# A change to a kernel

A Trainium2 kernel in Tile for eight cores. Each change is traced through the code before it is run; then its result is given, and at the end why.

## The kernel

This version passes the check below. Lines that stand in the diff are not repeated here, as marked.

~~~python
import concourse.bass as bass
import concourse.tile as tile
from concourse import mybir
F32 = mybir.dt.float32
BF16 = mybir.dt.bfloat16
AF = mybir.ActivationFunctionType
OP = mybir.AluOpType
AX = mybir.AxisListType
PSUM = bass.MemoryType.PSUM
P = 128
D = 256
H = 16
HD = 16
E = 8
F = 512
C = 128
EPS = 1e-5
def input_shard_spec():
    ax = ("core_a", "core_b", "hbm")
    return {"x": (ax, None, None), "ctx_1024": (ax, None, None)}
def kernel(tc, ins, outs):
    nc = tc.nc
# ... lines 23 to 28 stand in the diff
        act = st.enter_context(tc.tile_pool(name="act", bufs=1))
# ... lines 30 to 59 stand in the diff
            u_ = ctile(wpool, [P, 2, F], BF16, f"wu{e}")
            d_ = ctile(wpool, [P, 4, D], BF16, f"wd{e}")
            nc.sync.dma_start(out=g_[:], in_=ins["L0_ffn_kernel_gating_EDF"][e].rearrange("(k p) f -> p k f", p=P))
            nc.sync.dma_start(out=u_[:], in_=ins["L0_ffn_kernel_up_EDF"][e].rearrange("(k p) f -> p k f", p=P))
            nc.sync.dma_start(out=d_[:], in_=ins["L0_ffn_kernel_down_EFD"][e].rearrange("(k p) d -> p k d", p=P))
# ... lines 65 to 267 stand in the diff
                    for j in range(2):
# ... lines 269 to 312 stand in the diff
            cc.remote_dma_broadcast_einops(every[:], mine[:].rearrange("p b j d -> p (b j d)"), remote_sem=recv,
                                           repeat="R p f -> S p R f")
            cc.wait_inc(recv, 16, acquire=[every[:]])
        ov = out.rearrange("(r b) (p j) d -> b p r (j d)", b=2, j=2)
        for b in range(2):
            nc.sync.dma_start(out=ov[b], in_=every[:].rearrange("p r (b f) -> b p r f", b=2)[b])
~~~

## The check

Each version is built for the chip and then run in the instruction-level simulator with its race detector on. The run must end, and the outputs must be finite and agree with the reference within bounds. A version can fail by a data race, a semaphore race, a deadlock, NaN or inf, wrong values, a read of memory that it has not written, or a refusal by the build. The simulator fills memory that was never written with NaN and refuses most reads of bytes that still belong to an earlier tile. Tile gives a tile its slot at its first write; tiles of one tag take their slots in the order in which the code first writes them, while other ready work may be reordered; a deadlock over slots is found when the kernel is built.

## Change 1, to the kernel above

~~~diff
--- before.py
+++ after.py
@@ -23,6 +23,10 @@
     x, ctx = ins["x"], ins["ctx_1024"]
     out = outs[0]
     from contextlib import ExitStack
+    I32 = mybir.dt.int32
+    U32 = mybir.dt.uint32
+    F16 = mybir.dt.float16
+    ET = mybir.EngineType
     with ExitStack() as st:
         const = st.enter_context(tc.tile_pool(name="const", bufs=1))
         wpool = st.enter_context(tc.tile_pool(name="wpool", bufs=1))
@@ -30,30 +34,44 @@
         work = st.enter_context(tc.tile_pool(name="work", bufs=2))
         ps_s = st.enter_context(tc.tile_pool(name="ps_s", bufs=2, space=PSUM))
         ps_o = st.enter_context(tc.tile_pool(name="ps_o", bufs=1, space=PSUM))
-        ps_m = st.enter_context(tc.tile_pool(name="ps_m", bufs=1, space=PSUM))
+        ps_m = st.enter_context(tc.tile_pool(name="ps_m", bufs=2, space=PSUM))
         def ctile(pool, shape, dt, name):
             return pool.tile(shape, dt, name=name, tag=name)
+        def wtile(shape, dt, name, bufs=2):
+            return work.tile(shape, dt, name=name, tag=name, bufs=bufs)
+        def psum_m(shape, dt):
+            return ps_m.tile(shape, dt, name="pm", tag="m")
+        def psum_s(shape, dt=F32):
+            return ps_s.tile(shape, dt, name="sc", tag="sc")
+        def psum_o(shape=(P, 2, 512)):
+            return ps_o.tile(list(shape), F32, name="po", tag="po")
         xt = ctile(act, [P, 2, 2, D], BF16, "xt")
         ct = ctile(act, [P, 2, 2, D], BF16, "ct")
-        for b in range(2):
+        brow = ctile(const, [2, H, 32], BF16, "brow")
+        gt = ctile(const, [P, 2], BF16, "gt")
+        bvb = ctile(const, [P, D], BF16, "bvb")
+        wr = ctile(const, [P, 2, E], BF16, "wr")
+        w_in = {n: ctile(wpool, [P, 2, D], BF16, "raw" + n) for n in ("Wk", "Wq", "Wv")}
+        nc.vector.memset(brow[:], 0.0)
+        def ldw(n):
+            nc.scalar.dma_start(out=w_in[n][:], in_=ins["L0_xattn_" + n].rearrange("(k p) d -> p k d", p=P))
+        def ldx(b):
             nc.sync.dma_start(out=xt[:, b], in_=x[b].rearrange("(p j) d -> p j d", j=2))
+        def ldc(b):
             nc.sync.dma_start(out=ct[:, b], in_=ctx[b].rearrange("(p j) d -> p j d", j=2))
-        w_in = {}
-        for n in ("Wk", "Wq", "Wv"):
-            t = ctile(wpool, [P, 2, D], BF16, "raw" + n)
-            nc.scalar.dma_start(out=t[:], in_=ins["L0_xattn_" + n].rearrange("(k p) d -> p k d", p=P))
-            w_in[n] = t
-        brow = ctile(const, [2, H, 32], BF16, "brow")
-        nc.vector.memset(brow[:], 0.0)
-        nc.gpsimd.dma_start(out=brow[0:1, :, 0:HD], in_=ins["L0_xattn_bq"].rearrange("(o h i) -> o h i", o=1, h=H))
-        nc.gpsimd.dma_start(out=brow[1:2, :, 0:HD], in_=ins["L0_xattn_bk"].rearrange("(o h i) -> o h i", o=1, h=H))
-        bvb = ctile(const, [P, D], BF16, "bvb")
-        nc.gpsimd.dma_start(out=bvb[:], in_=ins["L0_xattn_bv"][:].partition_broadcast(P))
-        gt = ctile(const, [P, 2], BF16, "gt")
-        nc.gpsimd.dma_start(out=gt[:, 0:1], in_=ins["g_xattn"][:].partition_broadcast(P))
-        nc.gpsimd.dma_start(out=gt[:, 1:2], in_=ins["g_ffn"][:].partition_broadcast(P))
-        wr = ctile(const, [P, 2, E], BF16, "wr")
-        nc.gpsimd.dma_start(out=wr[:], in_=ins["L0_ffn_router_kernel_DE"].rearrange("(k p) e -> p k e", p=P))
+        ldx(0)
+        ldw("Wk")
+        ldc(0)
+        ldw("Wq")
+        nc.sync.dma_start(out=brow[0:1, :, 0:HD], in_=ins["L0_xattn_bq"].rearrange("(o h i) -> o h i", o=1, h=H))
+        nc.sync.dma_start(out=brow[1:2, :, 0:HD], in_=ins["L0_xattn_bk"].rearrange("(o h i) -> o h i", o=1, h=H))
+        ldw("Wv")
+        nc.sync.dma_start(out=gt[:, 0:1], in_=ins["g_xattn"][:].partition_broadcast(P))
+        ldx(1)
+        ldc(1)
+        nc.sync.dma_start(out=bvb[:], in_=ins["L0_xattn_bv"][:].partition_broadcast(P))
+        nc.sync.dma_start(out=gt[:, 1:2], in_=ins["g_ffn"][:].partition_broadcast(P))
+        nc.sync.dma_start(out=wr[:], in_=ins["L0_ffn_router_kernel_DE"].rearrange("(k p) e -> p k e", p=P))
         wg, wu, wd = [], [], []
         for e in range(E):
             g_ = ctile(wpool, [P, 2, F], BF16, f"wg{e}")
@@ -65,203 +83,248 @@
             wg.append(g_)
             wu.append(u_)
             wd.append(d_)
+        wqp = ctile(wpool, [P, 2, H, 32], BF16, "wqp")
+        wkp = ctile(wpool, [P, 2, H, 32], BF16, "wkp")
+        wvT = ctile(wpool, [P, 2, D], BF16, "wvT")
+        nc.vector.memset(wkp[:], 0.0)
+        nc.vector.memset(wqp[:], 0.0)
+        dume = ctile(const, [P, 1], F32, "dume")
+        nc.vector.memset(dume[:], 0.0)
+        nc.scalar.activation(dume[:], dume[:], AF.Exp)
         ident = ctile(const, [P, P], BF16, "ident")
         nc.gpsimd.memset(ident[:], 0.0)
         nc.gpsimd.affine_select(out=ident[:], in_=ident[:], compare_op=OP.not_equal, fill=1.0, base=0,
                                 pattern=[[-1, P]], channel_multiplier=1)
-        triu = ctile(const, [P, P], BF16, "triu")
-        nc.gpsimd.memset(triu[:], 1.0)
-        nc.gpsimd.affine_select(out=triu[:], in_=triu[:], compare_op=OP.is_gt, fill=0.0, base=0,
-                                pattern=[[1, P]], channel_multiplier=-1)
-        ones = ctile(const, [P, P], BF16, "ones")
-        nc.vector.memset(ones[:], 1.0)
-        iotac = ctile(const, [P, C], BF16, "iotac")
-        nc.gpsimd.iota(iotac[:], pattern=[[1, C]], base=0, channel_multiplier=0,
-                       allow_small_or_imprecise_dtypes=True)
         mhalf = ctile(const, [P, 2], F32, "mhalf")
         nc.gpsimd.memset(mhalf[:], -0.5)
+        va = ctile(act, [P, 2, 2, H, HD + 1], BF16, "va")
+        nc.gpsimd.memset(va[:, :, :, :, HD:HD + 1], 1.0)
         tg = ctile(const, [P, 2], F32, "tg")
-        nc.scalar.activation(tg[:], gt[:], AF.Tanh)
-        def layernorm(src_tiles, n, tagp):
-            mv = work.tile([P, n, 2], F32, name="mv", tag="mv" + tagp)
-            for i, s in enumerate(src_tiles):
-                bs = work.tile([P, 6], F32, name="bs", tag="bs")
-                nc.vector.bn_stats(out=bs[:], in_=s)
-                nc.vector.bn_aggr(out=mv[:, i, :], in_=bs[:])
-            ve = work.tile([P, n], F32, name="ve", tag="ve" + tagp)
+        def layernorm(srcs, tagp):
+            n = len(srcs)
+            mv = wtile([P, n, 2], F32, "mv" + tagp)
+            bs = wtile([P, n, 6], F32, "bs" + tagp)
+            for i, s in enumerate(srcs):
+                nc.vector.bn_stats(out=bs[:, i], in_=s)
+                nc.vector.bn_aggr(out=mv[:, i, :], in_=bs[:, i])
+            ve = wtile([P, n], F32, "ve" + tagp)
             nc.vector.tensor_scalar(out=ve[:], in0=mv[:, :, 1], scalar1=EPS, scalar2=None, op0=OP.add)
-            rs = work.tile([P, n], F32, name="rs", tag="rs" + tagp)
+            rs = wtile([P, n], F32, "rs" + tagp)
             nc.gpsimd.tensor_tensor(out=rs[:], in0=ve[:], in1=mhalf[:, 0:n], op=OP.pow)
             return mv, rs
-        def psum_m(shape, dt, tag="m", bufs=2):
-            return ps_m.tile(shape, dt, name="pm", tag=tag, bufs=bufs)
-        wqp = ctile(wpool, [P, 2, H, 32], BF16, "wqp")
-        wkp = ctile(wpool, [P, 2, H, 32], BF16, "wkp")
-        wvT = ctile(wpool, [P, 2, D], BF16, "wvT")
-        nc.gpsimd.memset(wqp[:], 0.0)
-        nc.gpsimd.memset(wkp[:], 0.0)
-        for n, dst in (("Wk", wkp), ("Wq", wqp), ("Wv", wvT)):
+        bqk = ctile(const, [P, 4, 2], F32, "bqk")
+        cT = ctile(act, [P, 2, 4, P], BF16, "cT")
+        xnT = ctile(act, [P, 2, 4, P], BF16, "xnT")
+        qT = ctile(act, [P, 2, 4, 2 * P], BF16, "qT")
+        kT = ctile(act, [P, 2, 4, 2 * P], BF16, "kT")
+        def w_transposes(n, dst, ev):
             pt = psum_m([P, 2, D], BF16)
             for dk in range(2):
                 for ek in range(2):
                     nc.tensor.transpose(out=pt[:, dk, ek * P:(ek + 1) * P],
                                         in_=w_in[n][:, ek, dk * P:(dk + 1) * P], identity=ident[:])
             if n == "Wv":
-                nc.vector.tensor_copy(out=dst[:], in_=pt[:])
+                ev(out=dst[:], in_=pt[:])
             else:
-                nc.vector.tensor_copy(out=dst[:, :, :, 0:HD], in_=pt[:].rearrange("p k (h i) -> p k h i", h=H))
+                ev(out=dst[:, :, :, 0:HD], in_=pt[:].rearrange("p k (h i) -> p k h i", h=H))
+        def xpose(src, b, dst, ev):
+            pt = psum_m([P, 2, 2, P], BF16)
+            for j in range(2):
+                for dk in range(2):
+                    nc.tensor.transpose(out=pt[:, dk, j], in_=src[:, j, dk * P:(dk + 1) * P], identity=ident[:])
+            ev(out=dst[:, :, 2 * b:2 * b + 2], in_=pt[:])
+        def proj(b, dst, wp, src, bi, alloc, ng, engs):
+            for g0 in range(0, 4, ng):
+                pp = alloc([P, ng, 2 * P], F32)
+                for gg in range(ng):
+                    g = g0 + gg
+                    for dk in range(2):
+                        nc.tensor.matmul(pp[:, gg], lhsT=wp[:, dk, 4 * g:4 * g + 4].rearrange("p h i -> p (h i)"),
+                                         rhs=src[:, dk, 2 * b:2 * b + 2].rearrange("p j t -> p (j t)"),
+                                         start=(dk == 0), stop=(dk == 1))
+                for gg in range(ng):
+                    g = g0 + gg
+                    if engs[g] == "v":
+                        nc.vector.tensor_scalar(out=dst[:, b, g], in0=pp[:, gg], scalar1=bqk[:, g, bi:bi + 1],
+                                                scalar2=None, op0=OP.add)
+                    else:
+                        nc.scalar.activation(dst[:, b, g], pp[:, gg], AF.Identity, bias=bqk[:, g, bi:bi + 1])
+        def ln1(b):
+            mv, rs = layernorm([xt[:, b, j] for j in range(2)], "1")
+            xn = wtile([P, 2, D], BF16, "xn")
+            for j in range(2):
+                nc.vector.tensor_scalar(out=xn[:, j], in0=xt[:, b, j], scalar1=mv[:, j, 0:1],
+                                        scalar2=rs[:, j:j + 1], op0=OP.subtract, op1=OP.mult)
+            return xn
+        def vproj(b):
+            pv = psum_m([P, 2, D], F32)
+            for j in range(2):
+                for dk in range(2):
+                    nc.tensor.matmul(pv[:, j], lhsT=cT[:, dk, 2 * b + j], rhs=wvT[:, dk],
+                                     start=(dk == 0), stop=(dk == 1))
+            nc.vector.tensor_scalar(out=va[:, b, :, :, 0:HD], in0=pv[:].rearrange("p j (h i) -> p j h i", h=H),
+                                    scalar1=tg[:, 0:1], scalar2=None, op0=OP.mult)
+        vcopy = nc.vector.tensor_copy
+        def acopy(out, in_):
+            nc.scalar.copy(out=out, in_=in_)
+        xn0 = ln1(0)
+        w_transposes("Wk", wkp, acopy)
+        xpose(ct[:, 0], 0, cT, acopy)
+        w_transposes("Wq", wqp, vcopy)
         pb = psum_m([P, 4, 2], BF16)
         for g in range(4):
             nc.tensor.transpose(out=pb[:, g, :], in_=brow[:, 4 * g:4 * g + 4, :].rearrange("o h i -> o (h i)"),
                                 identity=ident[0:2, 0:2])
-        bqk = ctile(const, [P, 4, 2], F32, "bqk")
-        nc.vector.tensor_copy(out=bqk[:], in_=pb[:])
-        xnT = ctile(act, [P, 2, 4, P], BF16, "xnT")
-        cT = ctile(act, [P, 2, 4, P], BF16, "cT")
-        qT = ctile(act, [P, 2, 4, 2 * P], BF16, "qT")
-        kT = ctile(act, [P, 2, 4, 2 * P], BF16, "kT")
-        va = ctile(act, [P, 2, 2, H, HD + 1], BF16, "va")
-        nc.gpsimd.memset(va[:, :, :, :, HD:HD + 1], 1.0)
-        for b in range(2):
-            mv, rs = layernorm([xt[:, b, j] for j in range(2)], 2, "1")
-            xn = work.tile([P, 2, D], BF16, name="xn", tag="xn")
-            for j in range(2):
-                nc.vector.tensor_scalar(out=xn[:, j], in0=xt[:, b, j], scalar1=mv[:, j, 0:1],
-                                        scalar2=rs[:, j:j + 1], op0=OP.subtract, op1=OP.mult)
-            pt = psum_m([P, 2, 2, P], BF16)
-            for j in range(2):
-                for dk in range(2):
-                    nc.tensor.transpose(out=pt[:, dk, j], in_=ct[:, b, j, dk * P:(dk + 1) * P], identity=ident[:])
-            nc.vector.tensor_copy(out=cT[:, :, 2 * b:2 * b + 2], in_=pt[:])
-            pt = psum_m([P, 2, 2, P], BF16)
-            for j in range(2):
-                for dk in range(2):
-                    nc.tensor.transpose(out=pt[:, dk, j], in_=xn[:, j, dk * P:(dk + 1) * P], identity=ident[:])
-            nc.scalar.copy(out=xnT[:, :, 2 * b:2 * b + 2], in_=pt[:])
-            for (dst, wp, src, bi) in ((kT, wkp, cT, 1), (qT, wqp, xnT, 0)):
-                for g2 in range(2):
-                    pp = psum_m([P, 2, 2 * P], F32)
-                    for gg in range(2):
-                        g = g2 * 2 + gg
-                        for dk in range(2):
-                            nc.tensor.matmul(pp[:, gg], lhsT=wp[:, dk, 4 * g:4 * g + 4].rearrange("p h i -> p (h i)"),
-                                             rhs=src[:, dk, 2 * b:2 * b + 2].rearrange("p j t -> p (j t)"),
-                                             start=(dk == 0), stop=(dk == 1))
-                    for gg in range(2):
-                        g = g2 * 2 + gg
-                        if bi == 1:
-                            nc.vector.tensor_scalar(out=dst[:, b, g], in0=pp[:, gg], scalar1=bqk[:, g, bi:bi + 1],
-                                                    scalar2=None, op0=OP.add)
-                        else:
-                            nc.scalar.activation(dst[:, b, g], pp[:, gg], AF.Identity, bias=bqk[:, g, bi:bi + 1])
-            pv = psum_m([P, 2, D], F32)
-            for j in range(2):
-                for dk in range(2):
-                    nc.tensor.matmul(pv[:, j], lhsT=cT[:, dk, 2 * b + j], rhs=wvT[:, dk],
-                                     start=(dk == 0), stop=(dk == 1))
-            nc.vector.tensor_copy(out=va[:, b, :, :, 0:HD], in_=pv[:].rearrange("p j (h i) -> p j h i", h=H))
-        tbv = ctile(const, [P, D], F32, "tbv")
-        nc.vector.tensor_scalar(out=tbv[:], in0=bvb[:], scalar1=tg[:, 0:1], scalar2=None, op0=OP.mult)
-        xb = ctile(act, [P, 2, 2, D], F32, "xb")
-        for b in range(2):
-            for j in range(2):
-                nc.gpsimd.tensor_tensor(out=xb[:, b, j], in0=xt[:, b, j], in1=tbv[:], op=OP.add)
+        vcopy(out=bqk[:], in_=pb[:])
+        xpose(xn0, 0, xnT, vcopy)
+        proj(0, kT, wkp, cT, 1, psum_s, 4, "svvv")
+        proj(0, qT, wqp, xnT, 0, psum_s, 4, "vsss")
+        w_transposes("Wv", wvT, vcopy)
+        nc.scalar.activation(tg[:, 0:1], gt[:, 0:1], AF.Tanh)
+        vproj(0)
         x1 = ctile(act, [P, 2, 2, D], F32, "x1")
         mine = ctile(act, [P, 2, 2, D], BF16, "mine")
+        xb = ctile(act, [P, 2, 2, D], F32, "xb")
         def attention(b):
-            po = [ps_o.tile([P, H, HD + 1], F32, name=f"po{j}", tag=f"po{j}") for j in range(2)]
+            po = psum_o()
+            pov = po[:, :, 0:H * (HD + 1)].rearrange("p j (h i) -> p j h i", h=H)
             for hp in range(8):
                 g, hh = divmod(hp * 2, 4)
-                sc = ps_s.tile([P, 2, 2, 2 * P], F32, name="sc", tag="sc")
+                sc = psum_s([P, 2, 2, 2 * P])
                 for kt in range(2):
                     for i in range(2):
                         r = 32 * (hh + i)
                         nc.tensor.matmul(sc[:, i, kt], lhsT=kT[r:r + 32, b, g, kt * P:(kt + 1) * P],
                                          rhs=qT[r:r + 32, b, g, :], start=True, stop=True)
-                pr = work.tile([P, 2, 2, 2 * P], BF16, name="pr", tag="pr", bufs=3)
+                pr = wtile([P, 2, 2, 2 * P], BF16, "pr", 3)
                 nc.scalar.activation(pr[:], sc[:], AF.Exp, scale=0.25)
                 for i in range(2):
                     h = hp * 2 + i
                     for j in range(2):
                         for kt in range(2):
-                            nc.tensor.matmul(po[j][:, h], lhsT=pr[:, i, kt, j * P:(j + 1) * P], rhs=va[:, b, kt, h],
+                            nc.tensor.matmul(pov[:, j, h], lhsT=pr[:, i, kt, j * P:(j + 1) * P], rhs=va[:, b, kt, h],
                                              start=(kt == 0), stop=(kt == 1))
-            for j in range(2):
-                rl = work.tile([P, H], F32, name="rl", tag="rl")
-                nc.vector.reciprocal(out=rl[:], in_=po[j][:, :, HD])
-                nc.vector.tensor_scalar(out=rl[:], in0=rl[:], scalar1=tg[:, 0:1], scalar2=None, op0=OP.mult)
-                at = work.tile([P, H, HD], F32, name="at", tag="at")
-                nc.vector.tensor_tensor(out=at[:], in0=po[j][:, :, 0:HD],
-                                        in1=rl[:].unsqueeze(2).to_broadcast([P, H, HD]), op=OP.mult)
-                nc.vector.tensor_tensor(out=x1[:, b, j], in0=at[:].rearrange("p h i -> p (h i)"), in1=xb[:, b, j],
-                                        op=OP.add)
-        def moe(b):
-            mv, rs = layernorm([x1[:, b, j] for j in range(2)], 2, "2")
-            hi = work.tile([P, 2, D], BF16, name="hi", tag="hi")
-            lo = work.tile([P, 2, D], BF16, name="lo", tag="lo")
-            xf = work.tile([P, 2, D], F32, name="xf", tag="xf")
-            for j in range(2):
-                nc.vector.tensor_scalar(out=xf[:, j], in0=x1[:, b, j], scalar1=mv[:, j, 0:1],
+            rl = wtile([P, 2, H], F32, "rl")
+            nc.vector.reciprocal(out=rl[:], in_=pov[:, :, :, HD])
+            at = wtile([P, 2, H, HD], F32, "at")
+            nc.vector.tensor_tensor(out=at[:], in0=pov[:, :, :, 0:HD],
+                                    in1=rl[:].unsqueeze(3).to_broadcast([P, 2, H, HD]), op=OP.mult)
+            nc.vector.tensor_tensor(out=x1[:, b], in0=at[:].rearrange("p j h i -> p j (h i)"), in1=xb[:, b],
+                                    op=OP.add)
+        attention(0)
+        tbv = ctile(const, [P, D], F32, "tbv")
+        nc.gpsimd.tensor_scalar(out=tbv[:], in0=bvb[:], scalar1=tg[:, 0:1], scalar2=None, op0=OP.mult)
+        for b in range(2):
+            for j in range(2):
+                nc.gpsimd.tensor_tensor(out=xb[:, b, j], in0=xt[:, b, j], in1=tbv[:], op=OP.add)
+        xn1 = ln1(1)
+        xpose(ct[:, 1], 1, cT, vcopy)
+        xpose(xn1, 1, xnT, vcopy)
+        proj(1, kT, wkp, cT, 1, psum_m, 2, "vvvv")
+        proj(1, qT, wqp, xnT, 0, psum_m, 2, "vvvv")
+        vproj(1)
+        identf = ctile(const, [P, P], F32, "identf")
+        nc.gpsimd.tensor_copy(out=identf[:], in_=ident[:])
+        onesf = ctile(const, [P, P], F32, "onesf")
+        nc.gpsimd.memset(onesf[:], 1.0 / D)
+        tri = ctile(const, [P, P], BF16, "tri")
+        nc.gpsimd.memset(tri[:], 1.0)
+        nc.gpsimd.affine_select(out=tri[:], in_=tri[:], compare_op=OP.is_gt, fill=0.0, base=0,
+                                pattern=[[1, P]], channel_multiplier=-1)
+        nc.gpsimd.affine_select(out=tri[:], in_=tri[:], compare_op=OP.not_equal, fill=512.0, base=0,
+                                pattern=[[-1, P]], channel_multiplier=1)
+        ones = ctile(const, [P, P], BF16, "ones")
+        nc.gpsimd.memset(ones[:], 1.0)
+        iotac = ctile(const, [P, C], F16, "iotac")
+        nc.gpsimd.iota(iotac[:], pattern=[[1, C]], base=512, channel_multiplier=0,
+                       allow_small_or_imprecise_dtypes=True)
+        iota8 = ctile(const, [P, E], F32, "iota8")
+        nc.gpsimd.iota(iota8[:], pattern=[[1, E]], base=0, channel_multiplier=0,
+                       allow_small_or_imprecise_dtypes=True)
+        wrc = ctile(const, [P, 2, E], F32, "wrc")
+        wrf = ctile(const, [P, 2, E], F32, "wrf")
+        nc.gpsimd.tensor_copy(out=wrf[:], in_=wr[:])
+        pwm = psum_m([P, E], F32)
+        for dk in range(2):
+            nc.tensor.matmul(pwm[:], lhsT=onesf[:], rhs=wrf[:, dk], start=(dk == 0), stop=(dk == 1))
+        nc.vector.tensor_tensor(out=wrc[:], in0=wrf[:], in1=pwm[:].unsqueeze(1).to_broadcast([P, 2, E]),
+                                op=OP.subtract)
+        attention(1)
+        nc.scalar.activation(tg[:, 1:2], gt[:, 1:2], AF.Tanh)
+        def route(b):
+            R = {}
+            ptf = psum_m([P, 2, 2, P], F32)
+            for j in range(2):
+                for dk in range(2):
+                    nc.tensor.transpose(out=ptf[:, dk, j], in_=x1[:, b, j, dk * P:(dk + 1) * P], identity=identf[:])
+            x1T = wtile([P, 2, 2, P], F32, "x1T")
+            vcopy(out=x1T[:], in_=ptf[:])
+            pl = psum_m([P, 2, E], F32)
+            for j in range(2):
+                for dk in range(2):
+                    nc.tensor.matmul(pl[:, j], lhsT=x1T[:, dk, j], rhs=wrc[:, dk], start=(dk == 0), stop=(dk == 1))
+            mv, rs = layernorm([x1[:, b, j] for j in range(2)], "2")
+            lg = wtile([P, 2, E], F32, "lg")
+            vcopy(out=lg[:], in_=pl[:])
+            mx = wtile([P, 2, 8], F32, "mx")
+            ix = wtile([P, 2, 8], U32, "ix")
+            for j in range(2):
+                nc.vector.max(out=mx[:, j], in_=lg[:, j])
+                nc.vector.max_index(out=ix[:, j], in_max=mx[:, j], in_values=lg[:, j])
+            ixf = wtile([P, 2, 2], F32, "ixf")
+            vcopy(out=ixf[:], in_=ix[:, :, 0:2])
+            E12 = wtile([P, 2, 2, E], F32, "E12")
+            nc.vector.tensor_tensor(out=E12[:].rearrange("p j k e -> p (j k) e"),
+                                    in0=iota8[:].unsqueeze(1).to_broadcast([P, 4, E]),
+                                    in1=ixf[:].rearrange("p j k -> p (j k)").unsqueeze(2).to_broadcast([P, 4, E]),
+                                    op=OP.is_equal)
+            m2 = wtile([P, 2, E], BF16, "m2")
+            nc.vector.tensor_tensor(out=m2[:], in0=E12[:, :, 0], in1=E12[:, :, 1], op=OP.add)
+            pp = psum_m([P, 3, E], F32)
+            nc.tensor.matmul(pp[:, 0], lhsT=tri[:], rhs=m2[:, 0], start=True, stop=True)
+            nc.tensor.matmul(pp[:, 1], lhsT=ones[:], rhs=m2[:, 0], start=True, stop=False)
+            nc.tensor.matmul(pp[:, 1], lhsT=tri[:], rhs=m2[:, 1], start=False, stop=True)
+            for j in range(2):
+                nc.tensor.matmul(pp[:, 2], lhsT=ones[:], rhs=m2[:, j], start=(j == 0), stop=(j == 1))
+            pos = wtile([P, 3, E], F32, "pos")
+            vcopy(out=pos[:], in_=pp[:])
+            S = wtile([P, 2, E, C], BF16, "S")
+            for e in range(E):
+                for j in range(2):
+                    nc.vector.tensor_scalar(out=S[:, j, e], in0=iotac[:], scalar1=pos[:, j, e:e + 1], scalar2=None,
+                                            op0=OP.is_equal)
+            hi = wtile([P, 2, D], BF16, "hi")
+            for j in range(2):
+                nc.vector.tensor_scalar(out=hi[:, j], in0=x1[:, b, j], scalar1=mv[:, j, 0:1],
                                         scalar2=rs[:, j:j + 1], op0=OP.subtract, op1=OP.mult)
-            nc.vector.tensor_copy(out=hi[:], in_=xf[:])
-            nc.vector.tensor_tensor(out=lo[:], in0=xf[:], in1=hi[:], op=OP.subtract)
-            hlT = work.tile([P, 2, 2, 2, P], BF16, name="hlT", tag="hlT")
-            for s, src in enumerate((hi, lo)):
-                pt = psum_m([P, 2, 2, P], BF16)
-                for j in range(2):
-                    for dk in range(2):
-                        nc.tensor.transpose(out=pt[:, dk, j], in_=src[:, j, dk * P:(dk + 1) * P], identity=ident[:])
-                nc.vector.tensor_copy(out=hlT[:, s], in_=pt[:])
-            pl = psum_m([P, 2, E], F32)
-            for j in range(2):
-                for i, (s, dk) in enumerate(((0, 0), (0, 1), (1, 0), (1, 1))):
-                    nc.tensor.matmul(pl[:, j], lhsT=hlT[:, s, dk, j], rhs=wr[:, dk], start=(i == 0), stop=(i == 3))
-            lg = work.tile([P, 2, E], F32, name="lg", tag="lg")
-            nc.vector.tensor_copy(out=lg[:], in_=pl[:])
-            mx = work.tile([P, 2, 8], F32, name="mx", tag="mx")
-            for j in range(2):
-                nc.vector.max(out=mx[:, j], in_=lg[:, j])
-            es = work.tile([P, 2, 8], F32, name="es", tag="es")
-            nc.vector.tensor_tensor(out=es[:], in0=mx[:], in1=mx[:, :, 0:1].to_broadcast([P, 2, 8]), op=OP.subtract)
-            nc.scalar.activation(es[:], es[:], AF.Exp)
-            p1 = work.tile([P, 2], F32, name="p1", tag="p1")
+            zz = wtile([P, 2, 8], F32, "zz")
+            nc.gpsimd.tensor_tensor(out=zz[:], in0=mx[:], in1=mx[:, :, 0:1].to_broadcast([P, 2, 8]), op=OP.subtract)
+            nc.gpsimd.tensor_tensor(out=zz[:], in0=zz[:], in1=rs[:].unsqueeze(2).to_broadcast([P, 2, 8]), op=OP.mult)
+            tz = wtile([P, 2, 8], F32, "tz")
+            nc.scalar.activation(tz[:], zz[:], AF.Tanh, scale=0.5)
+            dn = wtile([P, 2, 8], F32, "dn")
+            nc.vector.tensor_scalar(out=dn[:], in0=tz[:], scalar1=-1.0, scalar2=1.0, op0=OP.mult, op1=OP.add)
+            nc.vector.reciprocal(out=dn[:], in_=dn[:])
+            es = wtile([P, 2, 8], F32, "es")
+            nc.vector.scalar_tensor_tensor(out=es[:], in0=tz[:], scalar=1.0, in1=dn[:], op0=OP.add, op1=OP.mult)
+            p1 = wtile([P, 2], F32, "p1")
             nc.vector.tensor_reduce(out=p1[:], in_=es[:], axis=AX.X, op=OP.add)
             nc.vector.reciprocal(out=p1[:], in_=p1[:])
-            dd = work.tile([P, 2], F32, name="dd", tag="dd")
+            dd = wtile([P, 2], F32, "dd")
             nc.vector.scalar_tensor_tensor(out=dd[:], in0=es[:, :, 1], scalar=-1.0, in1=p1[:], op0=OP.add, op1=OP.mult)
-            th = work.tile([P, 2], F32, name="th", tag="th")
+            th = wtile([P, 2], F32, "th")
             nc.scalar.activation(th[:], dd[:], AF.Tanh, scale=-0.5)
-            w2 = work.tile([P, 2], F32, name="w2", tag="w2")
-            nc.vector.tensor_scalar(out=w2[:], in0=th[:], scalar1=-0.5, scalar2=0.5, op0=OP.mult, op1=OP.add)
-            m2 = work.tile([P, 2, E], BF16, name="m2", tag="m2")
-            nc.vector.tensor_tensor(out=m2[:], in0=lg[:], in1=mx[:, :, 1:2].to_broadcast([P, 2, E]), op=OP.is_ge)
-            m1 = work.tile([P, 2, E], F32, name="m1", tag="m1")
-            nc.vector.tensor_tensor(out=m1[:], in0=lg[:], in1=mx[:, :, 0:1].to_broadcast([P, 2, E]), op=OP.is_ge)
-            wt = work.tile([P, 2, E], BF16, name="wt", tag="wt")
-            ta = work.tile([P, 2, E], F32, name="ta", tag="ta")
-            nc.vector.tensor_tensor(out=ta[:], in0=m1[:], in1=th[:].unsqueeze(2).to_broadcast([P, 2, E]), op=OP.mult)
-            tb = work.tile([P, 2, E], F32, name="tb", tag="tb")
-            nc.vector.tensor_tensor(out=tb[:], in0=m2[:], in1=w2[:].unsqueeze(2).to_broadcast([P, 2, E]), op=OP.mult)
-            nc.vector.tensor_tensor(out=wt[:], in0=ta[:], in1=tb[:], op=OP.add)
-            pp = psum_m([P, 2, E], F32)
-            nc.tensor.matmul(pp[:, 0], lhsT=triu[:], rhs=m2[:, 0], start=True, stop=True)
-            nc.tensor.matmul(pp[:, 1], lhsT=ones[:], rhs=m2[:, 0], start=True, stop=False)
-            nc.tensor.matmul(pp[:, 1], lhsT=triu[:], rhs=m2[:, 1], start=False, stop=True)
-            po_ = work.tile([P, 2, E], F32, name="po_", tag="po_")
-            nc.vector.scalar_tensor_tensor(out=po_[:], in0=pp[:], scalar=1.0, in1=m2[:], op0=OP.add, op1=OP.mult)
-            posm = work.tile([P, 2, E], BF16, name="posm", tag="posm")
-            nc.vector.tensor_scalar(out=posm[:], in0=po_[:], scalar1=-1.0, scalar2=None, op0=OP.add)
-            S = work.tile([P, 2, E, C], BF16, name="S", tag="S")
-            for j in range(2):
-                nc.vector.tensor_tensor(out=S[:, j], in0=iotac[:].unsqueeze(1).to_broadcast([P, E, C]),
-                                        in1=posm[:, j].unsqueeze(2).to_broadcast([P, E, C]), op=OP.is_equal)
-            pw = psum_m([P, E], F32)
-            for e in range(E):
-                for j in range(2):
-                    nc.tensor.matmul(pw[:, e:e + 1], lhsT=S[:, j, e], rhs=wt[:, j, e:e + 1], start=(j == 0), stop=(j == 1))
-            wsl = work.tile([P, E], F32, name="wsl", tag="wsl")
-            nc.vector.tensor_copy(out=wsl[:], in_=pw[:])
-            xg = work.tile([P, 2, E, C], BF16, name="xg", tag="xg")
+            w12 = wtile([P, 2, 2], F32, "w12")
+            nc.gpsimd.tensor_scalar(out=w12[:, :, 0], in0=th[:], scalar1=0.5, scalar2=0.5, op0=OP.mult, op1=OP.add)
+            nc.gpsimd.tensor_scalar(out=w12[:, :, 1], in0=th[:], scalar1=-0.5, scalar2=0.5, op0=OP.mult, op1=OP.add)
+            wa = wtile([P, 2, 2, E], F32, "wa")
+            nc.gpsimd.tensor_tensor(out=wa[:].rearrange("p j k e -> p (j k) e"),
+                                    in0=E12[:].rearrange("p j k e -> p (j k) e"),
+                                    in1=w12[:].rearrange("p j k -> p (j k)").unsqueeze(2).to_broadcast([P, 4, E]),
+                                    op=OP.mult)
+            wt = wtile([P, 2, E], BF16, "wt")
+            nc.gpsimd.tensor_tensor(out=wt[:], in0=wa[:, :, 0], in1=wa[:, :, 1], op=OP.add)
+            xg = wtile([P, 2, E, C], BF16, "xg")
             for eg in range(2):
                 for m in range(2):
                     pg = psum_m([P, 4, C], F32)
@@ -269,44 +332,54 @@
                         nc.tensor.matmul(pg[:].rearrange("p e c -> p (e c)"), lhsT=hi[:, j, m * P:(m + 1) * P],
                                          rhs=S[:, j, 4 * eg:4 * eg + 4].rearrange("p e c -> p (e c)"),
                                          start=(j == 0), stop=(j == 1))
-                    nc.any.tensor_copy(out=xg[:, m, 4 * eg:4 * eg + 4], in_=pg[:])
-            ST = work.tile([P, E, 2, P], BF16, name="ST", tag="ST")
+                    (vcopy if m == 0 else acopy)(out=xg[:, m, 4 * eg:4 * eg + 4], in_=pg[:])
+            pw = psum_m([P, E], F32)
+            for e in range(E):
+                for j in range(2):
+                    nc.tensor.matmul(pw[:, e:e + 1], lhsT=S[:, j, e], rhs=wt[:, j, e:e + 1], start=(j == 0), stop=(j == 1))
+            wsl = wtile([P, E], F32, "wsl")
+            vcopy(out=wsl[:], in_=pw[:])
+            R.update(xg=xg, S=S, wsl=wsl, pos=pos)
+            return R
+        def scat_t(R):
+            ST = wtile([P, E, 2, P], BF16, "ST")
             for eg in range(2):
                 pt = psum_m([P, 4, 2, P], BF16)
                 for ei in range(4):
                     for j in range(2):
-                        nc.tensor.transpose(out=pt[:, ei, j], in_=S[:, j, 4 * eg + ei], identity=ident[:])
-                nc.any.tensor_copy(out=ST[:, 4 * eg:4 * eg + 4], in_=pt[:])
-            ys = work.tile([P, E, D], BF16, name="ys", tag="ys")
+                        nc.tensor.transpose(out=pt[:, ei, j], in_=R["S"][:, j, 4 * eg + ei], identity=ident[:])
+                (vcopy if eg else acopy)(out=ST[:, 4 * eg:4 * eg + 4], in_=pt[:])
+            R["ST"] = ST
+        def experts(b, R):
+            xg, wsl = R["xg"], R["wsl"]
+            ys = wtile([P, E, D], BF16, "ys")
             for e in range(E):
-                pg = psum_m([P, 4, C], F32)
-                for f in range(4):
-                    for dk in range(2):
-                        nc.tensor.matmul(pg[:, f], lhsT=wg[e][:, dk, f * P:(f + 1) * P], rhs=xg[:, dk, e],
-                                         start=(dk == 0), stop=(dk == 1))
-                sg = work.tile([P, 4, C], BF16, name="sg", tag="sg", bufs=3)
-                nc.scalar.activation(sg[:], pg[:], AF.Silu)
-                pu = psum_m([P, 4, C], F32)
-                for f in range(4):
-                    for dk in range(2):
-                        nc.tensor.matmul(pu[:, f], lhsT=wu[e][:, dk, f * P:(f + 1) * P], rhs=xg[:, dk, e],
-                                         start=(dk == 0), stop=(dk == 1))
-                hT = work.tile([P, 4, C], BF16, name="hT", tag="hT", bufs=3)
-                nc.vector.tensor_tensor(out=hT[:], in0=pu[:], in1=sg[:], op=OP.mult)
+                pgu = psum_s([P, 2, 4, C])
+                for gu, w in ((0, wg), (1, wu)):
+                    for f in range(4):
+                        for dk in range(2):
+                            nc.tensor.matmul(pgu[:, gu, f], lhsT=w[e][:, dk, f * P:(f + 1) * P], rhs=xg[:, dk, e],
+                                             start=(dk == 0), stop=(dk == 1))
+                sg = wtile([P, 4, C], BF16, "sg", 3)
+                nc.scalar.activation(sg[:], pgu[:, 0], AF.Silu)
+                hT = wtile([P, 4, C], BF16, "hT", 3)
+                nc.vector.tensor_tensor(out=hT[:], in0=pgu[:, 1], in1=sg[:], op=OP.mult)
                 py = psum_m([P, D], F32)
                 for f in range(4):
                     nc.tensor.matmul(py[:], lhsT=hT[:, f], rhs=wd[e][:, f], start=(f == 0), stop=(f == 3))
                 nc.scalar.activation(ys[:, e], py[:], AF.Copy, scale=wsl[:, e:e + 1])
-            for j in range(2):
-                pf = psum_m([P, D], F32)
+            pf = psum_o()
+            for j in range(2):
                 for e in range(E):
-                    nc.tensor.matmul(pf[:], lhsT=ST[:, e, j], rhs=ys[:, e], start=(e == 0), stop=(e == E - 1))
-                nc.vector.scalar_tensor_tensor(out=mine[:, b, j], in0=pf[:], scalar=tg[:, 1:2], in1=x1[:, b, j],
+                    nc.tensor.matmul(pf[:, j, 0:D], lhsT=R["ST"][:, e, j], rhs=ys[:, e], start=(e == 0), stop=(e == E - 1))
+                nc.vector.scalar_tensor_tensor(out=mine[:, b, j], in0=pf[:, j, 0:D], scalar=tg[:, 1:2], in1=x1[:, b, j],
                                                op0=OP.mult, op1=OP.add)
-        attention(0)
-        attention(1)
-        moe(0)
-        moe(1)
+        R0 = route(0)
+        scat_t(R0)
+        R1 = route(1)
+        experts(0, R0)
+        scat_t(R1)
+        experts(1, R1)
         every = ctile(act, [P, 8, 1024], BF16, "every")
         with tc.collective(replica_groups=[list(range(8))], shared_outs=[every[:]], sems=1) as cc:
             (recv,) = cc.sems
~~~

### Trace

1. Hunks, in order.
   - Hunk 1 adds dtype aliases.
   - Hunk 2 sets `ps_m` to bufs=2 with tag `m`, adds tile helpers (`psum_s` tag `sc`, `psum_o` tag `po`), reorders the input loads, and moves the small ones from gpsimd to sync.
   - Hunk 3a moves memsets, adds `dume`, splits projection into `xpose`, `proj`, `ln1` and `vproj`, and folds `tg[:, 0:1]` into `va`.
   - Hunk 3b merges the two `po` tiles into one, moves `tbv` and `xb`, and interleaves batch 1 with attention.
   - Hunk 3c rewrites routing: float32 logits, `max_index`, `tri` with 512 on its diagonal, tanh softmax.
   - Hunk 4 puts the experts' gate and up into one `sc` tile, `pf` into `po`, and reorders route and experts.

2. PSUM budget.
   - Tag `sc` is 4 KiB: `[P,2,2,256]`, `[P,4,256]` and `[P,2,4,128]` in F32 are 4096 bytes each. Two slots take 4 banks.
   - `po` `[P,2,512]` F32 is 4096 bytes, one slot, 2 banks.
   - `m` peaks at 2048 bytes (`[P,2,2,P]` F32, `[P,4,2,P]` BF16), two slots, 2 banks.
   - The total is 8 of 8, so it fits.

3. Input loads. Does moving the small loads to sync ask HWDGE to cast? The Trainium skill states that a casting DMA belongs to GpSimd only. The tiles are BF16; `x`, `ctx` and the expert weights already go by sync into BF16 tiles, so those are BF16 in DRAM. The DRAM dtype of the biases, gates and router is not printed. That leaves a small doubt. `brow` is zeroed before its two row loads, and its transpose reads it afterwards.

4. Projection. `proj(0, kT, ..., "svvv")` has ScalarE read `pp[:, 0]` and VectorE read `pp[:, 1]`. Each is 256 F32 = 1 KiB, so both lie in one bank. Can the two engines collide? The Trainium skill says that even reads against reads collide in a bank and quadrant. Tile's bank tracker serializes same-bank pairs of two engines within a tensor, so this closes. Each group's dk=0 and dk=1 matmuls run together before the next `start`, so no open group loses its bits.

5. Value scaling. `vproj(0)` reads `tg[:, 0:1]`, and `nc.scalar.activation(tg[:, 0:1], gt[:, 0:1], AF.Tanh)` stands just before it. The ones column of `va` stays 1.0, so the denominator is unscaled and the quotient carries the gate. This matches the removed multiply of `rl`.

6. Attention output in the new tile. `pov` uses 16*17 = 272 of 512 columns per j, one bank per j. For h=0, j=0 the kt=0 and kt=1 matmuls are adjacent; the same holds for h=7 and for h=15, j=1. `reciprocal` reads column 16 of each head, which the ones column fills. This part is sound.

7. The tail of attention reads `xb`: `nc.vector.tensor_tensor(out=x1[:, b], in0=at[:]..., in1=xb[:, b], op=OP.add)`. Who writes `xb[:, 0]` before that read? The tile is made by `xb = ctile(act, [P, 2, 2, D], F32, "xb")` before `def attention(b)`, and that line only names it. The only writes are `nc.gpsimd.tensor_tensor(out=xb[:, b, j], in0=xt[:, b, j], in1=tbv[:], op=OP.add)`.

8. The call order decides it. After the definition comes `attention(0)`; then `tbv = ctile(...)`, the gpsimd multiply into `tbv`, and the loop that writes `xb` for b=0,1 and j=0,1. A Python call traces the body at the call, so the add reading `xb[:, 0]` is traced with b=0 before any write of `xb`. In the removed code the `xb` loop stood above both attention calls.

9. Could Tile reorder the later write ahead of the read? Tile tracks read-after-write from writes already traced. For the earlier read, the later write is a write-after-read, which holds the write back until the read is done. So no legal schedule puts the four gpsimd adds first. Also, `xb` has no slot before its first write, and `bufs=1` with its own tag offers no earlier contents. The read of `xb[:, 0]` therefore has no producer: 512 F32 per partition never written. `attention(1)` comes after the loop, so `xb[:, 1]` is written in time; only batch 0 is hit.

10. Routing values, checked on. `tri` ends with 1 where m>k, 512 on the diagonal and 0 elsewhere, so a chosen token has pos = 512 + earlier count. An unchosen one has at most 255, below the first `iotac` value of 512. F16 holds 512 to 639 exactly. `wrc` subtracts the column mean over D, so x1·wrc equals the centred logit before `rs`. (1+tanh(z/2))/(1-tanh(z/2)) is exp(z), and `dn` lies between 1 and 2 since z≤0. `w12` gives 0.5±0.5·th, as the removed `m1`/`m2` sum did.

11. New operands. `identf` and `x1` are both F32, as is the transpose output `ptf`. The added gpsimd instructions touch SBUF tiles only. `max_index` writes U32 `ix`, which is converted into `ixf` before the compare. Nothing illegal shows.

12. Slots in experts. `pgu[:, 0]` and `pgu[:, 1]` are 512 F32 each, separate banks for ScalarE and VectorE. `psum_m` tiles are consumed in the order first written; `po` serves attention 0, attention 1, then `pf` twice. `S`, `xg`, `wsl` and `ST` have two slots for R0 and R1. No wait circle appears.

13. Weighing. The certain fault is the first: `attention(0)` consumes `xb[:, 0]` before the only code that fills it, on every schedule. If the bytes were merely read they would be NaN fill, but the unwritten read itself is met before any NaN reaches an output. The doubt over DRAM dtypes in step 3 is merely possible and ranks below. The forecast is a failure by a read of memory never written.

Verdict before the run: it reads memory that it has not written, or goes out of bounds (chance of passing: 3 in 100).

### Result

The version read memory that it had not written, or went out of bounds.

~~~text
concourse.bass_interp.WorkerFailure: Worker process crashed during simulation: 1 (exit code 1), 2 (exit code 1), 3 (exit code 1), 4 (exit code 1), 5 (exit code 1), 6 (exit code 1), 7 (exit code 1), 8 (exit code 1)
Worker 1 raised RuntimeError: Attempt to read data for sbuf tensor xb_293 (id: 59) accessed memory that's uninitialized
(The other workers' errors are in this exception's `raised`, and on stderr.)
~~~

## Trying a fix

Steps 7 to 9 found this fault. The message's `xb_293` is the tile `xb`, and all eight workers crashed, worker 1 with this error. `attention(0)` reads `xb[:, 0]` above the loop that fills it. The repair must trace `tbv` and that loop before the call.

~~~diff
--- before.py
+++ after.py
@@ -212,5 +212,4 @@
             nc.vector.tensor_tensor(out=x1[:, b], in0=at[:].rearrange("p j h i -> p j (h i)"), in1=xb[:, b],
                                     op=OP.add)
-        attention(0)
         tbv = ctile(const, [P, D], F32, "tbv")
         nc.gpsimd.tensor_scalar(out=tbv[:], in0=bvb[:], scalar1=tg[:, 0:1], scalar2=None, op0=OP.mult)
@@ -218,4 +217,5 @@
             for j in range(2):
                 nc.gpsimd.tensor_tensor(out=xb[:, b, j], in0=xt[:, b, j], in1=tbv[:], op=OP.add)
+        attention(0)
         xn1 = ln1(1)
         xpose(ct[:, 1], 1, cT, vcopy)
~~~

The add in `attention(0)` now has the gpsimd writes of `xb[:, 0]` as traced producers. Their inputs `xt`, `bvb` and `tg[:, 0:1]` are all written earlier. No tile is added and the order of first writes to the PSUM tags stays the same, so the total stays at 8 banks. The remaining risk is a fault behind the first one, in the rewritten routing or the experts; steps 10 to 12 give no sign of one. Chance of passing: 88 in 100.

The patched version passed the check.

The pass confirms that `xb[:, 0]` was the unwritten read and that no second fault stops the check; the patched version was not run on a chip. The patch cures the fault: the add now waits for real writes. It keeps every part of the change except the place of `attention(0)` above the `tbv` and `xb` lines, and batch 1's projection is still traced after `attention(0)`.

## Why change 1 failed

The deciding rule comes from Tile's tracking of accesses in the order in which the code traces them: a write traced after a read waits for that read and cannot supply it. Before the change the `xb` loop stood above both attention calls, and that order protected the add.

A chip would be harmed too (not run): the wait order is compiled in, so the add that makes `x1[:, 0]` would take leftover SBUF contents for `xb[:, 0]`, and batch 0 would be wrong.

The trace in hindsight. Steps 7 to 9 decided it and hold. In step 9, "512 F32 per partition" recounts to 2 times 256, correct.

The bank total (4 + 2 + 2 = 8), the 272 columns and the 512 to 639 range recount correctly.

Step 3 left the DRAM dtypes of the small loads open. The patched version keeps those sync loads and passes, so that doubt is settled for the check. Step 12 asserted the slot order briefly rather than walking through it; the patched version, which shares that code, meets no deadlock at build. Step 4 rests on Tile's bank tracking, which the pass does not prove for a chip.

To carry over. When a change turns straight-line code into helpers and reorders their calls, list, for each part of a tile that a helper reads, the line that writes it, and check that this line is traced before the read: either before that call, or inside the helper above the read. A write before a later call is not enough.
